# AdaLN + FFN kernel: up-weight load split in two and sharing semaphores with the output stores, and a trimmed wait in the activation engine's block loop

A Trainium2 kernel in raw Bass, reviewed for correctness before it was run.

## The reference

~~~python
import numpy as np
import jax
import jax.numpy as jnp
def _softmax(x, axis=-1):
    return jax.nn.softmax(x, axis=axis)
def _gelu(x):
    return jax.nn.gelu(x, approximate=True)
def _silu(x):
    return jax.nn.silu(x)
def _sigmoid(x):
    return jax.nn.sigmoid(x)
def _layernorm(x, axis=-1, eps=1e-05):
    m = jnp.mean(x, axis=axis, keepdims=True)
    v = jnp.var(x, axis=axis, keepdims=True)
    return (x - m) / jnp.sqrt(v + eps)
def _scatter_add(tgt, idx, src, axis=0):
    return tgt.at[idx].add(src)
def _segment_sum(src, seg, n):
    return jax.ops.segment_sum(src, seg, n)
kernel_name = 'mk_adaln_ffn_d1_seqx_r8_5d811b'
def setup_inputs(seed: int=0):
    np.random.seed(seed)
    _w = jnp.asarray
    def _rec_inputs():
        import jax
        import jax.numpy as jnp
        _rk = jax.random.key(seed)
        x = -7.109e-05 + 0.9999 * jax.random.normal(jax.random.fold_in(_rk, 1), (128, 32, 256), jnp.float32)
        _lenS = 32 - jax.random.randint(jax.random.fold_in(_rk, 7), (128,), 0, max(1, 32 // 4) + 1, jnp.int32)
        _lenS2 = 32 - jax.random.randint(jax.random.fold_in(_rk, 8), (128,), 0, max(1, 32 // 4) + 1, jnp.int32)
        itok_B_1_198 = jax.random.randint(jax.random.fold_in(_rk, 11), (128,), 1, 199, jnp.int32)
        return (x, itok_B_1_198)
    x, itok_B_1_198 = _rec_inputs()
    def _L0_cond_setup():
        import jax, jax.numpy as jnp
        import numpy as np
        B, C, T = (128, 32, 256)
        S, D = (200, 32)
        key = jax.random.key(seed)
        k1, k2, k3 = jax.random.split(key, 3)
        x = jax.random.normal(k1, (B, C, T), dtype=jnp.float32)
        conditions = jax.random.randint(k2, (B,), 0, S, dtype=jnp.int64)
        weights = jax.random.normal(k3, (S, C, D), dtype=jnp.float32) / jnp.sqrt(jnp.float32(C))
        return {'x': x, 'conditions': conditions, 'weights': weights}
    _L0_cond_all = _L0_cond_setup()
    _L0_cond_in = {k: v for k, v in _L0_cond_all.items() if k in ('weights',)}
    del _L0_cond_all
    def _L0_ffn_setup():
        import jax, jax.numpy as jnp
        import numpy as np
        HID = 256
        INTER = 1024
        NEXP = 8
        TOPK = 2
        EPS = 1e-05
        def _mock_fused_moe(x, selected_experts, routing_weights, expert_weight):
            y = jnp.einsum('bsh,hd->bsd', x, expert_weight)
            scale = routing_weights.sum(axis=-1, keepdims=True)
            return y * scale
        key = jax.random.key(seed)
        ks = jax.random.split(key, 6)
        s = lambda fan_in: 1.0 / np.sqrt(fan_in)
        return {'hidden_states': jax.random.normal(ks[0], (4, 512, HID), dtype=jnp.float32), 'gate_w': jax.random.uniform(ks[1], (HID, NEXP), jnp.float32, -s(HID), s(HID)), 'up_w': jax.random.uniform(ks[2], (HID, INTER), jnp.float32, -s(HID), s(HID)), 'down_w': jax.random.uniform(ks[3], (INTER, HID), jnp.float32, -s(INTER), s(INTER)), 'expert_weight': jax.random.normal(ks[4], (HID, HID), dtype=jnp.float32), 'ln_gamma': jnp.ones((HID,), jnp.float32), 'ln_beta': jnp.zeros((HID,), jnp.float32)}
    _L0_ffn_all = _L0_ffn_setup()
    _L0_ffn_in = {k: v for k, v in _L0_ffn_all.items() if k in ('gate_w', 'up_w', 'down_w', 'expert_weight', 'ln_gamma', 'ln_beta')}
    del _L0_ffn_all
    return {'x': x, 'itok_B_1_198': itok_B_1_198, 'L0_cond_weights': _L0_cond_in['weights'], 'L0_ffn_gate_w': _L0_ffn_in['gate_w'], 'L0_ffn_up_w': _L0_ffn_in['up_w'], 'L0_ffn_down_w': _L0_ffn_in['down_w'], 'L0_ffn_expert_weight': _L0_ffn_in['expert_weight'], 'L0_ffn_ln_gamma': _L0_ffn_in['ln_gamma'], 'L0_ffn_ln_beta': _L0_ffn_in['ln_beta']}
def reference(x, itok_B_1_198, L0_cond_weights, L0_ffn_gate_w, L0_ffn_up_w, L0_ffn_down_w, L0_ffn_expert_weight, L0_ffn_ln_gamma, L0_ffn_ln_beta):
    import jax
    import jax.numpy as jnp
    def _L0_cond_ref(x, conditions, weights):
        import jax, jax.numpy as jnp
        import numpy as np
        B, C, T = (128, 32, 256)
        S, D = (200, 32)
        w = weights[conditions]
        return jnp.einsum('bct,bcd->bdt', x, w)
    def _L0_ffn_ref(hidden_states, gate_w, up_w, down_w, expert_weight, ln_gamma, ln_beta):
        import jax, jax.numpy as jnp
        import numpy as np
        HID = 256
        INTER = 1024
        NEXP = 8
        TOPK = 2
        EPS = 1e-05
        def _mock_fused_moe(x, selected_experts, routing_weights, expert_weight):
            y = jnp.einsum('bsh,hd->bsd', x, expert_weight)
            scale = routing_weights.sum(axis=-1, keepdims=True)
            return y * scale
        residuals = hidden_states
        logits = jnp.einsum('bsh,he->bse', hidden_states, gate_w)
        routing_weights, selected_experts = jax.lax.top_k(logits, TOPK)
        h = jnp.einsum('bsh,hi->bsi', residuals, up_w)
        h = jnp.square(jax.nn.relu(h))
        shared_out = jnp.einsum('bsi,ih->bsh', h, down_w)
        moe_out = _mock_fused_moe(hidden_states, selected_experts, routing_weights, expert_weight)
        y = shared_out + moe_out
        mu = y.mean(axis=-1, keepdims=True)
        var = jnp.mean(jnp.square(y - mu), axis=-1, keepdims=True)
        return (y - mu) * jax.lax.rsqrt(var + EPS) * ln_gamma + ln_beta
    x = x + _L0_ffn_ref(_L0_cond_ref(x, itok_B_1_198, L0_cond_weights), L0_ffn_gate_w, L0_ffn_up_w, L0_ffn_down_w, L0_ffn_expert_weight, L0_ffn_ln_gamma, L0_ffn_ln_beta)
    return x
_drawn_inputs = setup_inputs
def setup_inputs(seed=0):
    import zlib
    import numpy as np
    out = dict(_drawn_inputs(seed))
    spreads = {'L0_ffn_ln_gamma': (1.0, 0.2), 'L0_ffn_ln_beta': (0.0, 0.1)}
    factors = {}
    for name, (base, spread) in spreads.items():
        noise = np.random.default_rng([zlib.crc32(name.encode()), seed]).standard_normal(out[name].shape)
        drawn = base * np.exp(spread * noise) if base else spread * noise
        out[name] = jnp.asarray(drawn.astype(out[name].dtype))
    for name, factor in factors.items():
        out[name] = (out[name] * factor).astype(out[name].dtype)
    return out
~~~

## The kernel before

This version passed the check below.

~~~python
from contextlib import ExitStack
import concourse.bass as bass
from concourse import mybir
P = 128
ROWS_B, C, T, D = 128, 32, 256, 32
INTER, NEXP = 1024, 8
EPS = 1e-5
Q = P // C
GROUPS = ROWS_B // Q
TILES = 4
BLOCKS = GROUPS // TILES
TOK = TILES * P
K = T // P
CH = INTER // P
EG = T + NEXP
UPB = 4
HALF = CH // 2
def adaln_ffn(nc, x, cond, cond_w, gate_w, up_w, down_w, expert_w, gamma, beta, out):
    f32, f32r, i32 = mybir.dt.float32, mybir.dt.float32r, mybir.dt.int32
    ALU, ACT = mybir.AluOpType, mybir.ActivationFunctionType
    x_rows = x.rearrange("b c t -> (b c) t").rearrange("(g p) t -> p g t", p=P)
    out_rows = out.rearrange("b c t -> (b c) t").rearrange("(g p) t -> p g t", p=P)
    table = cond_w.rearrange("s c d -> (s c) d")
    ctx = ExitStack()
    with ctx:
        def sb(name, shape, dt=f32):
            return ctx.enter_context(nc.sbuf_tensor(name, shape, dt))
        def bank(name):
            return ctx.enter_context(nc.psum_tensor(name, [P, 512], f32))
        def sem(name):
            return ctx.enter_context(nc.semaphore(name))
        up_hi = sb("up_hi", [P, K, INTER], f32r)
        up_lo = sb("up_lo", [P, K, INTER], f32r)
        down_hl = sb("down_hl", [P, CH, 2, T], f32r)
        eg_hi = sb("eg_hi", [P, K, EG], f32r)
        eg_lo = sb("eg_lo", [P, K, EG], f32r)
        down_raw = sb("down_raw", [P, CH, T])
        eg_raw = sb("eg_raw", [P, K, EG])
        gamma_b = sb("gamma_b", [P, T])
        beta_b = sb("beta_b", [P, T])
        x_sb = sb("x_sb", [P, GROUPS, T])
        cond_b = sb("cond_b", [P, ROWS_B], i32)
        chan = sb("chan", [P, Q], i32)
        rows = sb("rows", [P, GROUPS], i32)
        w_raw = sb("w_raw", [P, GROUPS, D])
        w_hi = sb("w_hi", [P, GROUPS, D])
        mask = sb("mask", [P, TILES, Q, D])
        wd_hi = sb("wd_hi", [P, TILES, Q, D], f32r)
        wd_lo = sb("wd_lo", [P, TILES, Q, D], f32r)
        xs_hi = sb("xs_hi", [P, TILES, T], f32r)
        xs_lo = sb("xs_lo", [P, TILES, T], f32r)
        hid_hi = sb("hid_hi", [P, 2, K, TOK], f32r)
        hid_lo = sb("hid_lo", [P, 2, K, TOK], f32r)
        relu = sb("relu", [P, 2, TOK])
        square = sb("square", [P, 2, TOK])
        sq_hi = sb("sq_hi", [P, 2, CH, TOK], f32r)
        sq_lo = sb("sq_lo", [P, 2, CH, TOK], f32r)
        top8 = sb("top8", [P, 8])
        scale = sb("scale", [P, 2])
        moe = sb("moe", [P, TILES, T])
        y_half = sb("y_half", [P, T])
        y = sb("y", [P, 2, T])
        stats = sb("stats", [P, 6])
        meanvar = sb("meanvar", [P, 2, 2])
        var_eps = sb("var_eps", [P, 2])
        minus_half = sb("minus_half", [P, 1])
        eps = sb("eps", [P, 1])
        rstd = sb("rstd", [P, 2])
        result = sb("result", [P, 2, TILES, T])
        up_raw = result[:, :, :, :].rearrange("p a b t -> p (a b t)").rearrange("p (k i) -> p k i", k=K)
        up_ps = [bank(f"up_ps{n}") for n in range(UPB)]
        hid_ps = bank("hid_ps")
        moe_ps = bank("moe_ps")
        down_ps = [bank(f"down_ps{n}") for n in range(2)]
        x_landed = [sem("x_landed_even"), sem("x_landed_odd")]
        cond_landed, up_landed, down_landed, eg_landed, ln_landed = map(
            sem, ("cond_landed", "up_landed", "down_landed", "eg_landed", "ln_landed"))
        gathered_first, gathered_rest = sem("gathered_first"), sem("gathered_rest")
        stored = [sem("stored_even"), sem("stored_odd")]
        chan_ready, rows_ready, zeroed, mask_ready, consts_ready = map(
            sem, ("chan_ready", "rows_ready", "zeroed", "mask_ready", "consts_ready"))
        up_hi_ready, up_lo_ready, down_hi_ready, down_lo_ready, eg_hi_ready, eg_lo_ready = map(
            sem, ("up_hi_ready", "up_lo_ready", "down_hi_ready", "down_lo_ready", "eg_hi_ready", "eg_lo_ready"))
        w_hi_ready, w_lo_ready = sem("w_hi_ready"), sem("w_lo_ready")
        up_done, down_done, moe_done, hid_done = map(sem, ("up_done", "down_done", "moe_done", "hid_done"))
        relu_done, sq_hi_done, hid_hi_done, moe_scaled, x_hi_done = map(
            sem, ("relu_done", "sq_hi_done", "hid_hi_done", "moe_scaled", "x_hi_done"))
        square_done, hid_lo_done, top8_done, scale_done, wd_done = map(
            sem, ("square_done", "hid_lo_done", "top8_done", "scale_done", "wd_done"))
        y_half_done, y_done, bn_done, stats_done, scaled_done, result_done = map(
            sem, ("y_half_done", "y_done", "bn_done", "stats_done", "scaled_done", "result_done"))
        sq_lo_done, x_lo_done, xb_done, var_eps_done, rstd_done = map(
            sem, ("sq_lo_done", "x_lo_done", "xb_done", "var_eps_done", "rstd_done"))
        def wait(eng, s, count):
            if not isinstance(count, int) or count > 0:
                eng.wait_ge(s, count)
        def wait_apart(eng, s, count, settled, settled_at):
            eng.wait_ge(settled, settled_at)
            eng.wait_ge(s, count)
        def steps(eng, step):
            step(0, 0)
            with eng.Fori(0, BLOCKS // 2 - 1) as i:
                step(2 * i + 1, 1)
                step(2 * i + 2, 0)
            step(BLOCKS - 1, 1)
            step(BLOCKS, 0)
        def first(j):
            return isinstance(j, int) and j == 0
        def has_up(j):
            return not isinstance(j, int) or j < BLOCKS
        def has_next(j):
            return not isinstance(j, int) or j + 1 < BLOCKS
        def groups(j):
            return slice(TILES * j, TILES * j + TILES) if isinstance(j, int) else bass.ds(TILES * j, TILES)
        def group(j, t):
            return slice(TILES * j + t, TILES * j + t + 1) if isinstance(j, int) else bass.ds(TILES * j + t, 1)
        block = ctx.enter_context(nc.Block())
        @block.sync
        def _(sp):
            sp.dma_start(cond_b[:, :], cond.rearrange("(o b) -> o b", o=1).to_broadcast([P, ROWS_B])) \
                .then_inc(cond_landed, 16)
            for j in range(2):
                sp.dma_start(x_sb[:, groups(j), :], x_rows[:, groups(j), :]).then_inc(x_landed[j], 16)
            sp.dma_start(down_raw[:, :, :], down_w.rearrange("(c p) h -> p c h", p=P)).then_inc(down_landed, 16)
            sp.dma_start(gamma_b[:, :], gamma.rearrange("(o t) -> o t", o=1).to_broadcast([P, T])) \
                .then_inc(ln_landed, 16)
            sp.dma_start(beta_b[:, :], beta.rearrange("(o t) -> o t", o=1).to_broadcast([P, T])) \
                .then_inc(ln_landed, 16)
            with sp.Fori(1, BLOCKS // 2) as i:
                for par in range(2):
                    sp.wait_ge(x_landed[par], 16 * i)
                    sp.dma_start(x_sb[:, groups(2 * i + par), :], x_rows[:, groups(2 * i + par), :]) \
                        .then_inc(x_landed[par], 16)
            def store(j, par):
                sp.wait_ge(result_done, TILES * j + TILES)
                sp.dma_start(out_rows[:, groups(j), :], result[:, par, :, :]).then_inc(stored[par], 16)
            with sp.Fori(0, BLOCKS // 2 - 1) as i:
                store(2 * i, 0)
                store(2 * i + 1, 1)
            store(BLOCKS - 2, 0)
            for t in range(TILES):
                j = BLOCKS - 1
                sp.wait_ge(result_done, TILES * j + t + 1)
                sp.dma_start(out_rows[:, group(j, t), :], result[:, 1, t:t + 1, :]).then_inc(stored[1], 16)
            sp.wait_ge(stored[0], 16 * (BLOCKS // 2))
            sp.wait_ge(stored[1], 16 * (BLOCKS // 2 - 1 + TILES))
        @block.tensor
        def _(pe):
            def conditioning(j, par, k):
                if k == 0:
                    pe.wait_ge(x_hi_done, j + 1)
                    pe.wait_ge(x_lo_done, j + 1)
                    pe.wait_ge(wd_done, 2 * j + 2)
                wait(pe, hid_hi_done, K * j + k)
                wait(pe, hid_lo_done, K * j + k)
                for t in range(TILES):
                    dst = hid_ps[:, P * t:P * t + P]
                    a_hi = xs_hi[:, t, P * k:P * k + P]
                    a_lo = xs_lo[:, t, P * k:P * k + P]
                    b_hi = wd_hi[:, t, :, :].rearrange("p q d -> p (q d)")
                    b_lo = wd_lo[:, t, :, :].rearrange("p q d -> p (q d)")
                    pe.matmul(dst, a_lo, b_hi, start=True, stop=False)
                    pe.matmul(dst, a_hi, b_lo, start=False, stop=False)
                    mm = pe.matmul(dst, a_hi, b_hi, start=False, stop=True)
                mm.then_inc(hid_done, 1)
            def up(j, par, c):
                if c == 0:
                    pe.wait_ge(hid_hi_done, K * j + K)
                    pe.wait_ge(hid_lo_done, K * j + K)
                if first(j) and c in (0, HALF):
                    pe.wait_ge(up_hi_ready, 1 + c // HALF)
                    pe.wait_ge(up_lo_ready, 1 + c // HALF)
                wait(pe, square_done, CH * j + c - UPB + 1)
                dst = up_ps[c % UPB][:, :]
                for k in range(K):
                    w_h = up_hi[:, k, P * c:P * c + P]
                    w_l = up_lo[:, k, P * c:P * c + P]
                    pe.matmul(dst, w_l, hid_hi[:, par, k, :], start=(k == 0), stop=False)
                    pe.matmul(dst, w_h, hid_lo[:, par, k, :], start=False, stop=False)
                    mm = pe.matmul(dst, w_h, hid_hi[:, par, k, :], start=False, stop=(k == K - 1))
                mm.then_inc(up_done, 1)
            def down(j, par, t, half):
                if half == 0:
                    if first(j) and t == 0:
                        pe.wait_ge(down_hi_ready, 1)
                        pe.wait_ge(down_lo_ready, 1)
                    if t > 0:
                        wait(pe, y_done, TILES * j + t - 1)
                if t == 0:
                    pe.wait_ge(sq_hi_done, CH * j + HALF * (half + 1))
                    pe.wait_ge(sq_lo_done, CH * j + HALF * (half + 1))
                dst = down_ps[t % 2]
                for c in range(HALF * half, HALF * half + HALF):
                    pe.matmul(dst[:, :], sq_hi[:, par, c, P * t:P * t + P],
                              down_hl[:, c, :, :].rearrange("p s t -> p (s t)"),
                              start=(c == 0), stop=False)
                    mm = pe.matmul(dst[:, T:2 * T], sq_lo[:, par, c, P * t:P * t + P], down_hl[:, c, 0, :],
                                   start=False, stop=(c == CH - 1))
                if half == 1:
                    mm.then_inc(down_done, 1)
            def experts(j, par, t):
                if first(j) and t == 0:
                    pe.wait_ge(eg_hi_ready, 1)
                    pe.wait_ge(eg_lo_ready, 1)
                wait(pe, moe_scaled, TILES * j + t)
                dst = moe_ps[:, 0:EG]
                for k in range(K):
                    a_hi = hid_hi[:, par, k, P * t:P * t + P]
                    a_lo = hid_lo[:, par, k, P * t:P * t + P]
                    pe.matmul(dst, a_lo, eg_hi[:, k, :], start=(k == 0), stop=False)
                    pe.matmul(dst, a_hi, eg_lo[:, k, :], start=False, stop=False)
                    mm = pe.matmul(dst, a_hi, eg_hi[:, k, :], start=False, stop=(k == K - 1))
                mm.then_inc(moe_done, 1)
            def step(j, par):
                for c in range(CH):
                    if has_up(j):
                        up(j, par, c)
                    if not first(j):
                        down(j - 1, 1 - par, c // 2, c % 2)
                    if has_up(j) and c % 2 == 1:
                        experts(j, par, c // 2)
                    if has_next(j) and c in (2, 5):
                        conditioning(j + 1, 1 - par, c // 4)
            conditioning(0, 0, 0)
            conditioning(0, 0, 1)
            steps(pe, step)
        @block.scalar
        def _(act):
            act.dma_start(up_raw, up_w.rearrange("(k p) i -> p k i", p=P)).then_inc(up_landed, 16)
            act.dma_start(eg_raw[:, :, 0:T], expert_w.rearrange("(k p) h -> p k h", p=P)).then_inc(eg_landed, 16)
            act.dma_start(eg_raw[:, :, T:EG], gate_w.rearrange("(k p) e -> p k e", p=P)).then_inc(eg_landed, 16)
            def split_x(j, par):
                act.wait_ge(x_landed[par], 16 * (j // 2 + 1) if isinstance(j, int) else 8 * (j - par) + 16)
                wait(act, hid_done, K * j)
                act.activation(xs_hi[:, :, :], x_sb[:, groups(j), :], ACT.Copy).then_inc(x_hi_done, 1)
            def hidden(j, par, k):
                act.wait_ge(hid_done, K * j + k + 1)
                act.activation(hid_hi[:, par, k, :], hid_ps[:, :], ACT.Copy).then_inc(hid_hi_done, 1)
            def scale_moe(j, t):
                act.wait_ge(scale_done, TILES * j + t + 1)
                wait(act, y_done, TILES * (j - 1) + t + 1)
                act.activation(moe[:, t, :], moe_ps[:, 0:T], ACT.Copy, scale=scale[:, t % 2:t % 2 + 1]) \
                    .then_inc(moe_scaled, 1)
            def step(j, par):
                for c in range(CH):
                    if has_next(j) and c == 0:
                        split_x(j + 1, 1 - par)
                    if has_next(j) and c in (3, 6):
                        hidden(j + 1, 1 - par, c // 6)
                    if has_up(j):
                        n = CH * j + c
                        act.wait_ge(up_done, n + 1)
                        wait(act, square_done, n - 1)
                        act.activation(relu[:, c % 2, :], up_ps[c % UPB][:, :], ACT.Relu).then_inc(relu_done, 1)
                    if has_up(j) and c % 2 == 0 and c > 0:
                        scale_moe(j, c // 2 - 1)
                    if not first(j) and c == 0:
                        scale_moe(j - 1, TILES - 1)
                    if has_up(j):
                        if c == 0:
                            wait(act, down_done, TILES * (j - 1))
                        act.wait_ge(relu_done, n + 1)
                        act.activation(sq_hi[:, par, c, :], relu[:, c % 2, :], ACT.Square) \
                            .then_inc(sq_hi_done, 1)
            split_x(0, 0)
            act.wait_ge(gathered_first, 16 * TILES)
            act.activation(w_hi[:, 0:TILES, :].bitcast(f32r), w_raw[:, 0:TILES, :], ACT.Copy) \
                .then_inc(w_hi_ready, 1)
            act.wait_ge(up_landed, 16)
            for h in range(2):
                cols = slice(h * INTER // 2, (h + 1) * INTER // 2)
                act.activation(up_hi[:, :, cols], up_raw[:, :, cols], ACT.Copy).then_inc(up_hi_ready, 1)
            hidden(0, 0, 0)
            hidden(0, 0, 1)
            act.wait_ge(gathered_rest, 16 * (GROUPS - TILES))
            act.activation(w_hi[:, TILES:GROUPS, :].bitcast(f32r), w_raw[:, TILES:GROUPS, :], ACT.Copy) \
                .then_inc(w_hi_ready, 1)
            act.wait_ge(eg_landed, 32)
            act.activation(eg_hi[:, :, :], eg_raw[:, :, :], ACT.Copy).then_inc(eg_hi_ready, 1)
            act.wait_ge(down_landed, 16)
            act.activation(down_hl[:, :, 0, :], down_raw[:, :, :], ACT.Copy).then_inc(down_hi_ready, 1)
            steps(act, step)
        @block.vector
        def _(dve):
            def gather_rows():
                dve.wait_ge(cond_landed, 16)
                dve.wait_ge(chan_ready, 1)
                of_batch = cond_b[:, :].rearrange("p (g q) -> p g q", q=Q)
                for q in range(Q):
                    part = slice(C * q, C * q + C)
                    dve.tensor_scalar(rows[part, :], of_batch[part, :, q], float(C), chan[part, q:q + 1],
                                      ALU.mult, ALU.add).then_inc(rows_ready, 1)
            def split_w(n, g0, g1):
                dve.wait_ge(w_hi_ready, n)
                dve.tensor_tensor(w_raw[:, g0:g1, :], w_raw[:, g0:g1, :], w_hi[:, g0:g1, :], ALU.subtract) \
                    .then_inc(w_lo_ready, 1)
            def spread_w(j):
                if not isinstance(j, int) or j > 0:
                    dve.wait_ge(w_lo_ready, 2)
                else:
                    dve.wait_ge(w_lo_ready, 1)
                wait(dve, hid_done, K * j)
                for dst, src in ((wd_hi, w_hi), (wd_lo, w_raw)):
                    wide = src[:, groups(j), :].unsqueeze(2).to_broadcast([P, TILES, Q, D])
                    dve.tensor_tensor(dst[:, :, :, :], wide, mask[:, :, :, :], ALU.mult).then_inc(wd_done, 1)
            def hidden(j, par, k):
                dve.wait_ge(hid_hi_done, K * j + k + 1)
                dve.tensor_tensor(hid_lo[:, par, k, :], hid_ps[:, :], hid_hi[:, par, k, :].bitcast(f32),
                                  ALU.subtract).then_inc(hid_lo_done, 1)
            def gate(j, t):
                n = TILES * j + t
                if isinstance(j, int) and j == BLOCKS - 1 and t == TILES - 1:
                    dve.wait_ge(moe_done, n + 1)
                dve.max(top8[:, :], moe_ps[:, T:EG]).then_inc(top8_done, 1)
                dve.wait_ge(top8_done, n + 1)
                wait(dve, moe_scaled, n - 1)
                dve.tensor_tensor(scale[:, t % 2:t % 2 + 1], top8[:, 0:1], top8[:, 1:2], ALU.add) \
                    .then_inc(scale_done, 1)
            def total(j, t):
                n = TILES * j + t
                dve.wait_ge(down_done, n + 1)
                dve.wait_ge(moe_scaled, n + 1)
                dve.tensor_tensor(y_half[:, :], down_ps[t % 2][:, T:2 * T], moe[:, t, :], ALU.add) \
                    .then_inc(y_half_done, 1)
                dve.wait_ge(y_half_done, n + 1)
                dve.tensor_tensor(y[:, t % 2, :], down_ps[t % 2][:, 0:T], y_half[:, :], ALU.add) \
                    .then_inc(y_done, 1)
                dve.wait_ge(y_done, n + 1)
                dve.bn_stats(stats[:, :], y[:, t % 2, :]).then_inc(bn_done, 1)
                wait_apart(dve, bn_done, n + 1, mask_ready, Q)
                dve.bn_aggr(meanvar[:, t % 2, :], stats[:, :]).then_inc(stats_done, 1)
            def finish(j, par, t):
                n = TILES * j + t
                dve.wait_ge(stats_done, n + 1)
                dve.scalar_tensor_tensor(y[:, t % 2, :], y[:, t % 2, :], meanvar[:, t % 2, 0:1], gamma_b[:, :],
                                         ALU.subtract, ALU.mult).then_inc(scaled_done, 1)
                dve.wait_ge(scaled_done, n + 1)
                dve.wait_ge(rstd_done, n + 1)
                dve.wait_ge(xb_done, j + 1)
                if t == 0:
                    count = 16 * (j // 2) if isinstance(j, int) else 8 * (j - par)
                    wait(dve, stored[par], count)
                dve.scalar_tensor_tensor(result[:, par, t, :], y[:, t % 2, :], rstd[:, t % 2:t % 2 + 1],
                                         x_sb[:, group(j, t), :].rearrange("p o t -> p (o t)"),
                                         ALU.mult, ALU.add).then_inc(result_done, 1)
            def step(j, par):
                for c in range(CH):
                    if has_next(j) and c in (3, 6):
                        hidden(j + 1, 1 - par, c // 6)
                    if has_up(j):
                        n = CH * j + c
                        dve.wait_ge(relu_done, n + 1)
                        wait(dve, sq_lo_done, n - 1)
                        dve.scalar_tensor_tensor(square[:, c % 2, :], up_ps[c % UPB][:, :], 0.0,
                                                 relu[:, c % 2, :], ALU.max, ALU.mult).then_inc(square_done, 1)
                    if has_up(j) and c % 2 == 0 and c > 0:
                        gate(j, c // 2 - 1)
                    if not first(j) and c == 0:
                        gate(j - 1, TILES - 1)
                    if has_next(j) and c == 0:
                        spread_w(j + 1)
                    if not first(j) and c % 2 == 1:
                        total(j - 1, c // 2)
                        if c > 1:
                            finish(j - 1, 1 - par, c // 2 - 1)
                if not first(j):
                    finish(j - 1, 1 - par, TILES - 1)
            gather_rows()
            dve.memset(mask[:, :, :, :], 0.0).then_inc(zeroed, 1)
            dve.wait_ge(zeroed, 1)
            for q in range(Q):
                dve.memset(mask[C * q:C * q + C, :, q, :], 1.0).then_inc(mask_ready, 1)
            dve.wait_ge(mask_ready, Q)
            split_w(1, 0, TILES)
            spread_w(0)
            for h in range(2):
                cols = slice(h * INTER // 2, (h + 1) * INTER // 2)
                dve.wait_ge(up_hi_ready, h + 1)
                dve.tensor_tensor(up_lo[:, :, cols], up_raw[:, :, cols], up_hi[:, :, cols].bitcast(f32),
                                  ALU.subtract).then_inc(up_lo_ready, 1)
            hidden(0, 0, 0)
            hidden(0, 0, 1)
            split_w(2, TILES, GROUPS)
            dve.wait_ge(eg_hi_ready, 1)
            dve.tensor_tensor(eg_lo[:, :, :], eg_raw[:, :, :], eg_hi[:, :, :].bitcast(f32), ALU.subtract) \
                .then_inc(eg_lo_ready, 1)
            dve.wait_ge(down_hi_ready, 1)
            dve.tensor_tensor(down_hl[:, :, 1, :], down_raw[:, :, :], down_hl[:, :, 0, :].bitcast(f32),
                              ALU.subtract).then_inc(down_lo_ready, 1)
            dve.wait_ge(ln_landed, 32)
            steps(dve, step)
        @block.gpsimd
        def _(pool):
            def gather(g, landed):
                pool.indirect_dma_start(
                    out=w_raw[:, g, :], out_offset=None, in_=table,
                    in_offset=bass.IndirectOffsetOnAxis(ap=rows[:, g:g + 1], axis=0)).then_inc(landed, 16)
            def split_x(j):
                wait_apart(pool, x_hi_done, j + 1, consts_ready, 2)
                pool.tensor_tensor(xs_lo[:, :, :], x_sb[:, groups(j), :], xs_hi[:, :, :].bitcast(f32),
                                   ALU.subtract).then_inc(x_lo_done, 1)
            def add_beta(j):
                wait_apart(pool, x_lo_done, j + 1, ln_landed, 32)
                pool.tensor_tensor(x_sb[:, groups(j), :], x_sb[:, groups(j), :],
                                   beta_b[:, :].unsqueeze(1).to_broadcast([P, TILES, T]),
                                   ALU.add).then_inc(xb_done, 1)
            def inverse_std(j, t):
                n = TILES * j + t
                pool.wait_ge(stats_done, n + 1)
                pool.tensor_tensor(var_eps[:, t % 2:t % 2 + 1], meanvar[:, t % 2, 1:2], eps[:, :], ALU.add) \
                    .then_inc(var_eps_done, 1)
                pool.wait_ge(var_eps_done, n + 1)
                pool.tensor_tensor(rstd[:, t % 2:t % 2 + 1], var_eps[:, t % 2:t % 2 + 1], minus_half[:, :], ALU.pow) \
                    .then_inc(rstd_done, 1)
            def step(j, par):
                for c in range(CH):
                    if has_next(j) and c == 0:
                        split_x(j + 1)
                    if has_up(j):
                        n = CH * j + c
                        pool.wait_ge(square_done, n + 1)
                        pool.wait_ge(sq_hi_done, n + 1)
                        pool.tensor_tensor(sq_lo[:, par, c, :], square[:, c % 2, :],
                                           sq_hi[:, par, c, :].bitcast(f32), ALU.subtract).then_inc(sq_lo_done, 1)
                    if not first(j) and c % 2 == 0 and c > 0:
                        inverse_std(j - 1, c // 2 - 1)
                    if has_up(j) and c == 3:
                        add_beta(j)
                if not first(j):
                    inverse_std(j - 1, TILES - 1)
            pool.iota(chan[:, :], pattern=[[-C, Q]], base=0, channel_multiplier=1).then_inc(chan_ready, 1)
            pool.memset(minus_half[:, :], -0.5).then_inc(consts_ready, 1)
            pool.memset(eps[:, :], EPS).then_inc(consts_ready, 1)
            pool.wait_ge(rows_ready, Q)
            for g in range(TILES):
                gather(g, gathered_first)
            split_x(0)
            for g in range(TILES, GROUPS):
                gather(g, gathered_rest)
            pool.wait_ge(ln_landed, 32)
            pool.wait_ge(consts_ready, 2)
            steps(pool, step)
_INS = ["x", "itok_B_1_198", "L0_cond_weights", "L0_ffn_gate_w", "L0_ffn_up_w", "L0_ffn_down_w",
        "L0_ffn_expert_weight", "L0_ffn_ln_gamma", "L0_ffn_ln_beta"]
_OUT = ((ROWS_B, C, T), "float32")
def kernel(**inputs):
    import numpy as _np
    import concourse.bacc as _bacc
    from concourse import mybir as _mybir
    from concourse.bass_utils import run_bass_kernel_spmd as _run
    nc = _bacc.Bacc("TRN2", target_bir_lowering=False, num_devices=1)
    arrays, args = {}, []
    for name in _INS:
        a = _np.ascontiguousarray(inputs[name])
        arrays[f"in_{name}_dram"] = a
        args.append(nc.dram_tensor(f"in_{name}_dram", a.shape, _mybir.dt.from_np(a.dtype), kind="ExternalInput").ap())
    shape, dtype = _OUT
    args.append(nc.dram_tensor("out_0_dram", shape, _mybir.dt.from_np(_np.dtype(dtype)), kind="ExternalOutput").ap())
    adaln_ffn(nc, *args)
    r = _run(nc, [arrays], core_ids=[0])
    return r.results[0]["out_0_dram"]
~~~

## The change

The up-projection weights are staged in the buffer that later holds the results. The change loads them in two DMAs, one per half of that buffer, and counts each half's load and its later stores on one semaphore per half, `result_moved`. Every wait on that semaphore therefore includes the initial load. The ScalarE wait on `down_done` before reusing `sq_hi` is dropped, because `up_done` already places that write after the matmuls that read the old contents.

~~~diff
--- before.py
+++ after.py
@@ -72,12 +72,12 @@
         hid_ps = bank("hid_ps")
         moe_ps = bank("moe_ps")
         down_ps = [bank(f"down_ps{n}") for n in range(2)]
         x_landed = [sem("x_landed_even"), sem("x_landed_odd")]
-        cond_landed, up_landed, down_landed, eg_landed, ln_landed = map(
-            sem, ("cond_landed", "up_landed", "down_landed", "eg_landed", "ln_landed"))
+        cond_landed, down_landed, eg_landed, ln_landed = map(
+            sem, ("cond_landed", "down_landed", "eg_landed", "ln_landed"))
         gathered_first, gathered_rest = sem("gathered_first"), sem("gathered_rest")
-        stored = [sem("stored_even"), sem("stored_odd")]
+        result_moved = [sem("result_moved_even"), sem("result_moved_odd")]
         chan_ready, rows_ready, zeroed, mask_ready, consts_ready = map(
             sem, ("chan_ready", "rows_ready", "zeroed", "mask_ready", "consts_ready"))
         up_hi_ready, up_lo_ready, down_hi_ready, down_lo_ready, eg_hi_ready, eg_lo_ready = map(
             sem, ("up_hi_ready", "up_lo_ready", "down_hi_ready", "down_lo_ready", "eg_hi_ready", "eg_lo_ready"))
@@ -132,19 +132,19 @@
                     sp.dma_start(x_sb[:, groups(2 * i + par), :], x_rows[:, groups(2 * i + par), :]) \
                         .then_inc(x_landed[par], 16)
             def store(j, par):
                 sp.wait_ge(result_done, TILES * j + TILES)
-                sp.dma_start(out_rows[:, groups(j), :], result[:, par, :, :]).then_inc(stored[par], 16)
+                sp.dma_start(out_rows[:, groups(j), :], result[:, par, :, :]).then_inc(result_moved[par], 16)
             with sp.Fori(0, BLOCKS // 2 - 1) as i:
                 store(2 * i, 0)
                 store(2 * i + 1, 1)
             store(BLOCKS - 2, 0)
             for t in range(TILES):
                 j = BLOCKS - 1
                 sp.wait_ge(result_done, TILES * j + t + 1)
-                sp.dma_start(out_rows[:, group(j, t), :], result[:, 1, t:t + 1, :]).then_inc(stored[1], 16)
-            sp.wait_ge(stored[0], 16 * (BLOCKS // 2))
-            sp.wait_ge(stored[1], 16 * (BLOCKS // 2 - 1 + TILES))
+                sp.dma_start(out_rows[:, group(j, t), :], result[:, 1, t:t + 1, :]).then_inc(result_moved[1], 16)
+            sp.wait_ge(result_moved[0], 16 * (BLOCKS // 2 + 1))
+            sp.wait_ge(result_moved[1], 16 * (BLOCKS // 2 + TILES))
         @block.tensor
         def _(pe):
             def conditioning(j, par, k):
                 if k == 0:
@@ -225,9 +225,10 @@
             conditioning(0, 0, 1)
             steps(pe, step)
         @block.scalar
         def _(act):
-            act.dma_start(up_raw, up_w.rearrange("(k p) i -> p k i", p=P)).then_inc(up_landed, 16)
+            for k in range(K):
+                act.dma_start(up_raw[:, k, :], up_w[P * k:P * k + P, :]).then_inc(result_moved[k], 16)
             act.dma_start(eg_raw[:, :, 0:T], expert_w.rearrange("(k p) h -> p k h", p=P)).then_inc(eg_landed, 16)
             act.dma_start(eg_raw[:, :, T:EG], gate_w.rearrange("(k p) e -> p k e", p=P)).then_inc(eg_landed, 16)
             def split_x(j, par):
                 act.wait_ge(x_landed[par], 16 * (j // 2 + 1) if isinstance(j, int) else 8 * (j - par) + 16)
@@ -256,18 +257,17 @@
                         scale_moe(j, c // 2 - 1)
                     if not first(j) and c == 0:
                         scale_moe(j - 1, TILES - 1)
                     if has_up(j):
-                        if c == 0:
-                            wait(act, down_done, TILES * (j - 1))
                         act.wait_ge(relu_done, n + 1)
                         act.activation(sq_hi[:, par, c, :], relu[:, c % 2, :], ACT.Square) \
                             .then_inc(sq_hi_done, 1)
             split_x(0, 0)
             act.wait_ge(gathered_first, 16 * TILES)
             act.activation(w_hi[:, 0:TILES, :].bitcast(f32r), w_raw[:, 0:TILES, :], ACT.Copy) \
                 .then_inc(w_hi_ready, 1)
-            act.wait_ge(up_landed, 16)
+            for k in range(K):
+                act.wait_ge(result_moved[k], 16)
             for h in range(2):
                 cols = slice(h * INTER // 2, (h + 1) * INTER // 2)
                 act.activation(up_hi[:, :, cols], up_raw[:, :, cols], ACT.Copy).then_inc(up_hi_ready, 1)
             hidden(0, 0, 0)
@@ -337,10 +337,9 @@
                 dve.wait_ge(scaled_done, n + 1)
                 dve.wait_ge(rstd_done, n + 1)
                 dve.wait_ge(xb_done, j + 1)
                 if t == 0:
-                    count = 16 * (j // 2) if isinstance(j, int) else 8 * (j - par)
-                    wait(dve, stored[par], count)
+                    dve.wait_ge(result_moved[par], 16 * (j // 2) + 16 if isinstance(j, int) else 8 * (j - par) + 16)
                 dve.scalar_tensor_tensor(result[:, par, t, :], y[:, t % 2, :], rstd[:, t % 2:t % 2 + 1],
                                          x_sb[:, group(j, t), :].rearrange("p o t -> p (o t)"),
                                          ALU.mult, ALU.add).then_inc(result_done, 1)
             def step(j, par):
~~~

## The check

The check is the build for the chip, then a run in the instruction-level simulator with its race detector on. The run must end, and the outputs must be finite and agree with the reference within bounds. The ways it can end:

A. it passes
B. a data race: two accesses to the same memory (SBUF, PSUM or DRAM) that nothing orders, a PSUM bank conflict among them
C. a semaphore race: a wait that different increments can meet, or an increment or clear that is not ordered with a wait and can change what the wait sees
D. deadlock or hang: instructions wait on each other for ever, whether the build finds the cycle, the simulator stops, or the run times out
E. NaN or inf turns up in an output or on the way
F. wrong values: finite, but they differ from the reference by more than the check allows
G. a read of memory that was never written or still holds another tile's data, or an access out of bounds
H. the build refuses the kernel: no space, an operand or instruction that the hardware rules do not allow, or a check of the builder such as low-precision accumulation
I. the chip stops the program with an error

## The review, before the run

Sizes: ROWS_B=128, Q=4, GROUPS=32, TILES=4, BLOCKS=8, CH=8, K=2.

**`sq_hi` reuse without the `down_done` wait (least trusted place).**
- ScalarE writes `sq_hi[:, par, c, :]` in step j. The old contents were read by `down(j - 2, ...)`, which TensorE issues during step j-1, the last at c=7.
- `up(j, par, 0)` follows it in TensorE program order and ends with `mm.then_inc(up_done, 1)`.
- Before the square, ScalarE runs `act.wait_ge(up_done, n + 1)` with n = 8j+c. So up_done >= 8j+1 puts all of down(j-2) in the past, and the removed wait for `TILES * (j - 1)` was implied.
- This needs matmuls to complete in program order, which the Trainium skill's TensorE page states. The passing version already leaned on it: `hidden` overwrites `hid_hi` on `hid_done` alone, although `experts` of an earlier block read it.
- `sq_lo` on GpSimd waits for `sq_hi_done` n+1, so it inherits the same order.
- No other ScalarE instruction needed the removed wait, since the `up_done` wait comes earlier and is stronger.

**Aliasing of `up_raw` and `result`.** `up_raw` flattens (a b t) to 2048 and splits it with k=2, so `up_raw[:, k, :]` is exactly `result[:, k, :, :]`. Row 128k+p of `up_w` still lands at [p, k, :], and both DMA sides are [128, 1024]. ScalarE waits for both halves before the first `up_hi` copy, which matters because each copy reads both k. VectorE reads `up_raw` only after `up_hi_ready`, and writes `result` only after its waits on `down_done`, which follow `up_lo_ready` through the matmuls.

**`result_moved` counts.**
- Half 0: load 16, then stores j=0,2,4,6, total 80. The final wait is 16*(4+1)=80.
- Half 1: load 16, stores j=1,3,5, then four single-tile stores, total 128. The final wait is 16*(4+4)=128.
- VectorE waits before tile 0 of block j: 16 for j=0,1, 32 for j=2,3, 48 for j=4,5, 64 for j=6,7. Each is the load plus the previous stores of that half.
- Inside the loop, `8 * (j - par) + 16` gives 16i+16 for j=2i, par 0 and for j=2i+1, par 1. The conditional covers the whole sum on both sides.

**Two DMA queues on one semaphore.** A partial mix of increments would be dangerous if load and store overlapped. They cannot: a store waits for `result_done`, which follows VectorE's own wait for the load. It also follows the chain `up_hi_ready` → `up_lo_ready` → matmuls, which starts after ScalarE's waits for 16. Later stores of a half are likewise behind VectorE's wait for the earlier ones. The four last stores start after the wait for 64 and are awaited only as a total.

**Hang.** One wait is removed. The new minimum of 16 is met by loads issued at the head of the ScalarE queue, which wait on nothing. No remaining line uses `up_landed` or `stored`.

**PSUM.** The removed wait guarded a ScalarE instruction that reads and writes only SBUF. `relu` still holds `up_done`, VectorE's square still holds `relu_done`, and `up` still holds `square_done`. The `moe_ps` order between `gate`, `scale_moe` and `experts` is untouched.

**Build, space, numerics.** No buffer is added and the semaphore count falls by one. Slicing an AP with an integer index is already used in `gather_rows`. No arithmetic changed, and the same bytes are loaded, so there is no new unwritten read.

Chances: A 93%, B 2%, C 2%, D 1%, E 0.3%, F 0.5%, G 0.3%, H 0.7%, I 0.2%.

Forecast: A

## The result

The version passed the check.

## Why

**Reuse of `sq_hi` without the `down_done` wait.**
- In step j ScalarE writes `sq_hi[:, par, c, :]`. The last readers of the old contents are the matmuls of `down(j - 2, ...)`, which TensorE issues during step j-1, the last pair at c=7.
- TensorE issues `up(j, par, 0)` after them, and its last matmul carries `mm.then_inc(up_done, 1)`.
- ScalarE runs `act.wait_ge(up_done, n + 1)` earlier in the same pass of `c`, with n = 8j + c. A count of 8j+1 therefore already covers all of `down(j - 2)`.
- The removed `wait(act, down_done, TILES * (j - 1))` asked for less than that. It counted down groups up to block j-2, all issued before `up(j, par, 0)`.
- `sq_lo` inherits this order, because GpSimd waits for `sq_hi_done` n+1 before writing it.
- The earlier version already leaned on the same order: `hidden` overwrites `hid_hi` after ScalarE's waits on `hid_done` and `up_done`, with none on `moe_done`, and `experts` of an older block read it. That version passed.

A slip here would be a deeper pipeline, with `down(j - 2)` issued after `up(j, par, 0)`. Then a count of 8j+1 on `up_done` would say nothing about those reads, and the square could overwrite an operand still in use.

**The shared semaphore.**
- `up_raw[:, k, :]` occupies the same bytes as `result[:, k, :, :]`, so each half has one load and its own stores.
- Half 0 collects 16 for the load and 16 for each of blocks 0, 2, 4, 6, which is 80. The final wait is `16 * (BLOCKS // 2 + 1)`, also 80.
- Half 1 collects 16, three whole stores and four single-tile stores, which is 128. The final wait is `16 * (BLOCKS // 2 + TILES)`, also 128.
- VectorE's wait before tile 0 comes to 16, 32, 48 and 64 for block pairs (0,1), (2,3), (4,5), (6,7). That is the load plus every earlier store of that half.
- The symbolic form `8 * (j - par) + 16` gives 16i + 16 for both parities.

Had the `+ 16` been left out, block 2's wait would be 16. The load alone meets that, so VectorE could overwrite `result` while store 0 was still reading it. Without the extra 16 in the final waits, the program could end before the last store landed.

**Partial counts.** The Trainium skill's page "DMA: Bandwidth & Descriptors" warns that two DMAs in flight on one semaphore can meet a wait between them. Here load and store of a half never overlap: a store waits for `result_done`, which follows VectorE's own wait on `result_moved[par]`. Later stores of a half follow VectorE's wait for the earlier ones. Only the four last stores of half 1 can overlap on one semaphore, and nothing waits for a count partway through them.

**The split load.** Each `up_hi` copy reads both values of `k`, and the loop `act.wait_ge(result_moved[k], 16)` covers both halves first. Waiting for half 0 only would leave half 1 unordered against its load.

The pass agrees with these counts and orders. It does not show which chain the race detector followed. It does not show whether the split load or the dropped wait saves time. None of the slips above was tried (not run).

## On a chip

The dropped wait rests on a later matmul's increment proving that earlier matmuls have finished reading `sq_hi` and `sq_lo`; the Trainium skill's page "TensorE: Matmul & The Clock Gate" says matmuls start and complete in program order, but no chip run of this kernel is shown. The shared semaphore rests on the waits in the code, which keep the load and the whole-block stores of a half from being in flight together. Timing on a chip is not run.

## The review in hindsight

The forecast was right. The step that decided it was placing the readers in TensorE's issue order. The review found that `down(j - 2)` ends in step j-1, that `up(j, par, 0)` comes after it, and that `act.wait_ge(up_done, n + 1)` precedes the square. It then found a precedent in the passing version, `hidden` overwriting `hid_hi`, which showed that this kind of order had already been accepted.

The second deciding step was to count both halves of `result_moved` to their final values, 80 and 128. It also evaluated the wait inside the loop for both parities, and did not stop at matching totals. It asked whether partial increments from two queues could mix, and closed that with the `result_done` dependence and the fact that the four last stores are awaited only as a sum.

No real flaw stands out.

## What to carry to other kernels

When a wait is dropped as redundant, find the last reader of the old data in its engine's issue order. Then check that a wait which stays counts, directly or through another engine's wait, a compute instruction or a drain (not a nop or a DMA) issued after that reader on the same engine, and that this engine completes its compute in issue order: matmuls do, but DMAs on one queue are not ordered that way. When two kinds of DMA share one semaphore, recompute every wait, including the symbolic form inside loops and the final drain. Show too that no wait for a middle count can run while two of those DMAs are in flight.
